# Reordered super-block loads with one load semaphore per block, and a new row order and FB bank packing for the diagonal units

A Trainium2 kernel in raw Bass, reviewed for correctness before it was run.

## The reference

~~~python
import numpy as np
import jax
import jax.numpy as jnp
def _softmax(x, axis=-1):
    return jax.nn.softmax(x, axis=axis)
def _gelu(x):
    return jax.nn.gelu(x, approximate=True)
def _silu(x):
    return jax.nn.silu(x)
def _sigmoid(x):
    return jax.nn.sigmoid(x)
def _layernorm(x, axis=-1, eps=1e-05):
    m = jnp.mean(x, axis=axis, keepdims=True)
    v = jnp.var(x, axis=axis, keepdims=True)
    return (x - m) / jnp.sqrt(v + eps)
def _scatter_add(tgt, idx, src, axis=0):
    return tgt.at[idx].add(src)
def _segment_sum(src, seg, n):
    return jax.ops.segment_sum(src, seg, n)
kernel_name = 'mk_adj_resnorm_d1_adj_r2_4c9645'
def setup_inputs(seed: int=0):
    np.random.seed(seed)
    _w = jnp.asarray
    def _rec_inputs():
        import jax
        import jax.numpy as jnp
        _gk = jax.random.key(seed)
        x = -0.000929 + 1 * jax.random.normal(jax.random.fold_in(_gk, 1), (8, 2048, 64), jnp.float32)
        _w = (1.0 + jnp.arange(2048, dtype=jnp.float32)) ** (-0.5)
        _w = _w / _w.mean()
        _pij = jnp.clip(0.0078125 * _w[:, None] * _w[None, :], 0.0, 1.0)
        _a = jax.random.uniform(jax.random.fold_in(_gk, 2), (8, 2048, 2048)) < _pij
        _a = jnp.logical_or(_a, jnp.eye(2048, dtype=bool))
        _af = _a.astype(jnp.float32)
        _af = _af * jax.random.uniform(jax.random.fold_in(_gk, 3), (8, 2048, 2048), jnp.float32, 0.05, 1)
        adj = _af
        return (x, adj)
    x, adj = _rec_inputs()
    def _L0_gnn_setup():
        import jax, jax.numpy as jnp
        import numpy as np
        B, N, C, R = (4, 2048, 64, 16)
        EPS = 1e-12
        key = jax.random.key(seed)
        k_x, k_w, k_u = jax.random.split(key, 3)
        x = jax.random.normal(k_x, (B, N, C), dtype=jnp.float32)
        W = jax.random.uniform(k_w, (B, N, N), dtype=jnp.float32)
        U = 0.01 * jax.random.normal(k_u, (N, R), dtype=jnp.float32)
        w_scale = jnp.asarray(1.0, dtype=jnp.float32)
        return {'x': x, 'W': W, 'U': U, 'w_scale': w_scale}
    _L0_gnn_all = _L0_gnn_setup()
    _L0_gnn_in = {k: v for k, v in _L0_gnn_all.items() if k in ('U', 'w_scale')}
    del _L0_gnn_all
    return {'x': x, 'adj': adj, 'L0_gnn_U': _L0_gnn_in['U'], 'L0_gnn_w_scale': _L0_gnn_in['w_scale']}
def reference(x, adj, L0_gnn_U, L0_gnn_w_scale):
    import jax
    import jax.numpy as jnp
    def _L0_gnn_ref(x, W, U, w_scale):
        import jax, jax.numpy as jnp
        import numpy as np
        B, N, C, R = (4, 2048, 64, 16)
        EPS = 1e-12
        Ws = 0.5 * (W + jnp.swapaxes(W, -1, -2))
        A = jax.nn.sigmoid(U @ U.T)
        K = Ws * A[None, :, :]
        deg = jnp.maximum(K.sum(axis=-1), EPS)
        d = jax.lax.rsqrt(deg)
        K = K * d[:, :, None] * d[:, None, :]
        return w_scale * jnp.einsum('bnm,bmc->bnc', K, x)
    x = _layernorm(x + _L0_gnn_ref(x, adj, L0_gnn_U, L0_gnn_w_scale), axis=-1)
    return x
_drawn_inputs = setup_inputs
def setup_inputs(seed=0):
    import zlib
    import numpy as np
    out = dict(_drawn_inputs(seed))
    spreads = {}
    factors = {'L0_gnn_U': 64.0}
    for name, (base, spread) in spreads.items():
        noise = np.random.default_rng([zlib.crc32(name.encode()), seed]).standard_normal(out[name].shape)
        drawn = base * np.exp(spread * noise) if base else spread * noise
        out[name] = jnp.asarray(drawn.astype(out[name].dtype))
    for name, factor in factors.items():
        out[name] = (out[name] * factor).astype(out[name].dtype)
    return out
~~~

## The kernel before

This version passed the check below.

~~~python
import concourse.bass as bass
from concourse import mybir
from contextlib import ExitStack
def adjacency_resnorm_kernel(nc: bass.Bass, x: bass.AP, adj: bass.AP, U: bass.AP, w_scale: bass.AP, out: bass.AP):
    f32 = mybir.dt.float32
    ALU = mybir.AluOpType
    ACT = mybir.ActivationFunctionType
    AX = mybir.AxisListType
    P = 128
    B, N, C = x.shape
    RANK = U.shape[1]
    Q = 32
    W = P // Q
    T = N // P
    NS = T // W
    CH = W * P
    EPS_DEG = 1e-12
    EPS_LN = 1e-5
    UNITS = [(I, S) for S in range(NS) for I in range(S + 1)]
    UNITS[0:2] = [UNITS[1], UNITS[0]]
    SUPERS = [sb for I, S in UNITS for sb in ([(S, I), (I, S)] if I < S else [(S, S)])]
    NU, NSB = len(UNITS), len(SUPERS)
    ROWS = [(u, I, S, t, W if I < S else W - t) for u, (I, S) in enumerate(UNITS) for t in range(W)]
    NR = len(ROWS)
    PE_TURNS = [n for n, (_, I, S, _, _) in enumerate(ROWS) if I == S]
    POOL_JOINS = [n for n, (_, I, S, t, _) in enumerate(ROWS) if I < S and t in (1, 3)]
    DVE_JOINS = [n for n in range(NR) if n not in POOL_JOINS]
    MIRRORS = [(u, I, S, t, W if I < S else t) for u, (I, S) in enumerate(UNITS) for t in range(W) if I < S or t]
    NM, NPT, NPJ, NDJ = len(MIRRORS), len(PE_TURNS), len(POOL_JOINS), len(DVE_JOINS)
    def up_to(rows, n):
        return sum(r < n for r in rows)
    MIRRORS_AT = [[] for _ in range(NR + 1)]
    for m, (u, _, _, t, _) in enumerate(MIRRORS):
        MIRRORS_AT[min(W * (u + 1) + t + 1, NR)].append(m)
    EARLY, LAST_PAIR = 4, 26
    PAIRS_AT = [[] for _ in range(NR + 1)]
    late = [(k, h) for k in range(EARLY, NSB) for h in range(2)]
    PAIRS_AT[0] = [(k, h) for k in range(EARLY) for h in range(2)]
    for q, pair in enumerate(late):
        PAIRS_AT[1 + q * LAST_PAIR // len(late)].append(pair)
    PE_FINAL = 28
    ACT_COPY, ACT_HALF, ACT_ROOT = 20, 21, 31
    DVE_SCALE, DVE_MEANS, DVE_SQUARES, DVE_RSTD = 30, 34, 36, 38
    POOL_ADD_X, POOL_CENTRE, POOL_FINISH = 31, 35, 39
    a_at = [P * sum(ROWS[r][4] for r in range(n)) for n in range(NR + 1)]
    ctx = ExitStack()
    with ctx:
        def sb(name, shape):
            return ctx.enter_context(nc.sbuf_tensor(name, shape, f32))
        def sem(name):
            return ctx.enter_context(nc.semaphore(name))
        K = sb("K", [P, NS, NS, W, CH])
        E = sb("E", [P, W, CH])
        sums = sb("sums", [P, 2, CH])
        A = sb("A", [P, a_at[NR]])
        Z = sb("Z", [P, T, C])
        H = sb("H", [P, T, C])
        YT = sb("YT", [P, 2, CH])
        T1 = YT[:, :, :].rearrange("p h m -> p (h m)").rearrange("p (t c) -> p t c", c=C)
        UT = K[:, NS - 1, NS - 1, :, :].rearrange("p t m -> p (t m)")
        U4 = K[:, NS - 1, 0, :, :].rearrange("p t m -> p (t m)")
        ident = sb("ident", [P, P])
        u_in = sums[:, 0, 0:T * RANK].rearrange("p (t r) -> p t r", r=RANK)
        deg_parts = sb("deg_parts", [P, T, NS + 1])
        deg = sb("deg", [P, T])
        deg_c = sb("deg_c", [P, T])
        deg_root = sb("deg_root", [P, T])
        dinv = sb("dinv", [P, NS, W])
        ws = sb("ws", [P, 1])
        ws_half = sb("ws_half", [P, 1])
        s_out = sb("s_out", [P, T])
        total = sb("total", [P, T])
        mean = sb("mean", [P, T])
        sq_sum = sb("sq_sum", [P, T])
        std = sb("std", [P, T])
        rstd = sb("rstd", [P, T])
        eps_ln = sb("eps_ln", [P, 1])
        Y = ctx.enter_context(nc.psum_tensor("Y", [P, NS, CH], f32))
        FB = ctx.enter_context(nc.psum_tensor("FB", [P, 2, CH], f32))
        MB = ctx.enter_context(nc.psum_tensor("MB", [P, 2, CH], f32))
        YN = Y[:, :, :].rearrange("p s (t c) -> p (s t) c", c=P)
        def in_order(row):
            return row.rearrange("p (a t y) -> p t a y", a=W, t=W)
        def in_blocks(row):
            return row.rearrange("p (t a y) -> p t a y", a=W, t=W)
        def block_of(row, t):
            return row[:, P * t:P * (t + 1)]
        w_loaded = [sem(f"w_loaded{u}") for u in range(NU)]
        z_loaded = sem("z_loaded")
        h_loaded = sem("h_loaded")
        u_loaded = sem("u_loaded")
        ws_loaded = sem("ws_loaded")
        const_made = sem("const_made")
        u4_made = sem("u4_made")
        ut_turned = sem("ut_turned")
        ut_made = sem("ut_made")
        logits_made = sem("logits_made")
        a_made = sem("a_made")
        e_made = sem("e_made")
        pe_turned = sem("pe_turned")
        dve_turned = sem("dve_turned")
        add_done = sem("add_done")
        dve_joined = sem("dve_joined")
        pool_joined = sem("pool_joined")
        row_summed = sem("row_summed")
        mirror_done = sem("mirror_done")
        copy_done = sem("copy_done")
        deg_step = sem("deg_step")
        root_done = sem("root_done")
        ws_made = sem("ws_made")
        z_ready = sem("z_ready")
        scale_step = sem("scale_step")
        super_done = sem("super_done")
        yt_copied = sem("yt_copied")
        y_turned = sem("y_turned")
        half_copied = sem("half_copied")
        h_step = sem("h_step")
        hp_step = sem("hp_step")
        std_done = sem("std_done")
        out_stored = sem("out_stored")
        DEG_STEPS, H_STEPS, HP_STEPS, CONSTS, SCALE_STEPS = 3, 6, 4, 5, W * W
        x_v = x.rearrange("b (s a t y) c -> b s a y t c", a=W, t=W, y=Q)
        xn_v = x.rearrange("b (t p) c -> b p t c", p=P)
        out_v = out.rearrange("b (t p) c -> b p t c", p=P)
        adj_v = adj.rearrange("b (s a t y) m -> b s a y t m", a=W, t=W, y=Q)
        adj_g = adj.rearrange("b (s g y) m -> b s y g m", g=W * W, y=Q)
        def by_node(v, t0=0, t1=T):
            return v[:, t0:t1].unsqueeze(2).broadcast_to([P, t1 - t0, C])
        def bank_free(engine, b, n):
            before = (n - 2) % NR
            if n < 2 and isinstance(b, int):
                return
            if before in DVE_JOINS:
                engine.wait_ge(dve_joined, b * NDJ + (up_to(DVE_JOINS, n - 1) if n >= 2 else n - 1))
            else:
                engine.wait_ge(add_done, b * NR + n - 1)
        block = ctx.enter_context(nc.Block())
        @block.sync
        def _(sp):
            for s in range(NS):
                for a in range(W):
                    sp.dma_start(u_in[Q * a:Q * (a + 1), W * s:W * (s + 1), :],
                                 U.rearrange("(s a t y) r -> s a y t r", a=W, t=W, y=Q)[s, a]).then_inc(u_loaded, 16)
            def load_super(b, r, c):
                u = UNITS.index((min(r, c), max(r, c)))
                place = K[:, r, c, :, :]
                for a in reversed(range(W)):
                    part = slice(Q * a, Q * (a + 1))
                    if r > c:
                        sp.dma_start(place[part, :, :].rearrange("y t m -> y (t m)").rearrange("y (g m) -> y g m", m=P),
                                     adj_g[b, r, :, :, CH * c + P * a:CH * c + P * (a + 1)]).then_inc(w_loaded[u], 16)
                    else:
                        sp.dma_start(place[part, :, :],
                                     adj_v[b, r, a, :, :, CH * c:CH * (c + 1)]).then_inc(w_loaded[u], 16)
            def load_z(b):
                for s in range(NS):
                    for a in range(W):
                        sp.dma_start(Z[Q * a:Q * (a + 1), W * s:W * (s + 1), :], x_v[b, s, a]).then_inc(z_loaded, 16)
            def load_h(b):
                sp.dma_start(H[:, :, :], xn_v[b]).then_inc(h_loaded, 16)
            def store(b):
                sp.wait_ge(hp_step, b * HP_STEPS + 4)
                sp.dma_start(out_v[b], H[:, :, :]).then_inc(out_stored, 16)
            def batch(b, stores):
                for k in range(NSB):
                    sp.wait_ge(super_done, (b - 1) * NSB + k + 1)
                    load_super(b, *SUPERS[k])
                    if stores and k == 4:
                        store(b - 2)
                    if k == 8:
                        if stores:
                            sp.wait_ge(out_stored, (b - 1) * 16)
                        load_h(b - 1)
                load_z(b)
            for k in range(NSB):
                if SUPERS[k] == (NS - 1, 0):
                    sp.wait_ge(ut_turned, NS)
                if SUPERS[k] == (NS - 1, NS - 1):
                    sp.wait_ge(logits_made, NU)
                load_super(0, *SUPERS[k])
                if k == 3:
                    load_z(0)
            sp.dma_start(ws[:, :], w_scale.broadcast_to([P, 1])).then_inc(ws_loaded, 16)
            batch(1, False)
            with sp.Fori(2, B) as b:
                batch(b, True)
            store(B - 2)
            sp.wait_ge(out_stored, (B - 1) * 16)
            load_h(B - 1)
            store(B - 1)
            sp.wait_ge(out_stored, 16 * B)
        @block.gpsimd
        def _(pool):
            pool.memset(ident[:, :], 0.0).then_inc(const_made, 1)
            pool.memset(U4, 0.0).then_inc(const_made, 1)
            pool.memset(deg_parts[:, :, :], 0.0).then_inc(const_made, 1)
            pool.memset(eps_ln[:, :], EPS_LN).then_inc(const_made, 1)
            pool.wait_ge(const_made, 4)
            pool.affine_select(out=ident[:, :], in_=ident[:, :], compare_op=ALU.not_equal, fill=1.0, base=0,
                               pattern=[[-1, P]], channel_multiplier=1).then_inc(const_made, 1)
            def join(b, n, first):
                u, I, S, t, w = ROWS[n]
                if first:
                    pool.wait_ge(a_made, n + 1)
                pool.wait_ge(add_done, b * NR + n + 1)
                pool.tensor_tensor(K[:, I, S, t, :], sums[:, up_to(POOL_JOINS, n) % 2, :], A[:, a_at[n]:a_at[n + 1]], ALU.mult).then_inc(pool_joined, 1)
            def add_x(b):
                pool.wait_ge(h_step, b * H_STEPS + 2)
                pool.wait_ge(h_loaded, b * 16 + 16)
                pool.tensor_tensor(H[:, :, :], H[:, :, :], T1, ALU.add).then_inc(hp_step, 1)
            def centre(b):
                pool.wait_ge(h_step, b * H_STEPS + 4)
                pool.tensor_tensor(H[:, :, :], H[:, :, :], by_node(mean), ALU.subtract).then_inc(hp_step, 1)
                pool.wait_ge(hp_step, b * HP_STEPS + 2)
                pool.tensor_tensor(T1, H[:, :, :], H[:, :, :], ALU.mult).then_inc(hp_step, 1)
            def finish(b):
                pool.wait_ge(h_step, b * H_STEPS + 6)
                pool.tensor_tensor(H[:, :, :], H[:, :, :], by_node(rstd), ALU.mult).then_inc(hp_step, 1)
            def batch(b, first):
                for n in range(NR):
                    if n in POOL_JOINS:
                        join(b, n, first)
                    if not first and n == POOL_ADD_X:
                        add_x(b - 1)
                    if not first and n == POOL_CENTRE:
                        centre(b - 1)
                    if not first and n == POOL_FINISH:
                        finish(b - 1)
            batch(0, True)
            with pool.Fori(1, B) as b:
                batch(b, False)
            add_x(B - 1)
            centre(B - 1)
            finish(B - 1)
        @block.scalar
        def _(act):
            for c in range(NS):
                act.wait_ge(ut_turned, c + 1)
                act.activation(UT[:, CH * c:CH * (c + 1)], Y[:, c, :], ACT.Copy).then_inc(ut_made, 1)
            def sigmoids(u):
                act.wait_ge(logits_made, u + 1)
                for n in range(W * u, W * (u + 1)):
                    act.activation(A[:, a_at[n]:a_at[n + 1]], Y[:, n % W, 0:P * ROWS[n][4]],
                                   ACT.Sigmoid).then_inc(a_made, 1)
            def sum_row(b, n):
                _, I, S, t, _ = ROWS[n]
                act.wait_ge(pool_joined, b * NPJ + up_to(POOL_JOINS, n) + 1)
                act.activation(K[:, I, S, t, :], K[:, I, S, t, :], ACT.Copy,
                               accum_out=deg_parts[:, W * I + t, S:S + 1]).then_inc(row_summed, 1)
            def order(b, S):
                u = UNITS.index((S, S))
                act.wait_ge(w_loaded[u], (b + 1) * 16 * W)
                before = (UNITS.index((S - 1, S - 1)) if S else UNITS.index((NS - 1, NS - 1))) + 1
                if S or not isinstance(b, int):
                    act.wait_ge(add_done, (b if S else b - 1) * NR + W * before)
                for t in range(W):
                    act.activation(E[:, t, :].rearrange("p (t a y) -> p t a y", a=W, t=W), in_order(K[:, S, S, t, :]),
                                   ACT.Copy).then_inc(e_made, 1)
            def copy_mirror(b, m):
                _, I, S, t, w = MIRRORS[m]
                act.wait_ge(mirror_done, b * NM + m + 1)
                if I < S:
                    act.activation(K[:, S, I, t, :], MB[:, m % 2, :], ACT.Copy,
                                   accum_out=deg_parts[:, W * S + t, I:I + 1]).then_inc(copy_done, 1)
                else:
                    act.activation(K[:, S, S, t, 0:P * t], MB[:, m % 2, 0:P * t], ACT.Copy,
                                   accum_out=deg_parts[:, W * S + t, NS:NS + 1]).then_inc(copy_done, 1)
            def copy_products(b):
                act.wait_ge(super_done, b * NSB + NSB)
                for c in range(NS):
                    if c >= 2:
                        act.wait_ge(y_turned, b * NS + c - 1)
                    act.activation(YT[:, c % 2, :].rearrange("p (a t y) -> p a t y", a=W, t=W),
                                   Y[:, c, :].rearrange("p (t a y) -> p a t y", a=W, t=W), ACT.Copy).then_inc(yt_copied, 1)
            def copy_half(b):
                act.wait_ge(y_turned, b * NS + NS)
                act.activation(T1, YN[:, :, C:2 * C], ACT.Copy).then_inc(half_copied, 1)
            def deviation(b):
                act.wait_ge(h_step, b * H_STEPS + 5)
                act.activation(std[:, :], sq_sum[:, :], ACT.Sqrt, bias=eps_ln[:, 0:1],
                               scale=1.0 / C).then_inc(std_done, 1)
            def batch(b, first):
                if first:
                    sigmoids(0)
                    sigmoids(1)
                for m in range(NM):
                    u = MIRRORS[m][0]
                    if m == 0:
                        order(b, 0)
                    if m == 0 or MIRRORS[m - 1][0] < u:
                        if first and u + 2 < NU:
                            sigmoids(u + 2)
                        for n in POOL_JOINS:
                            if ROWS[n][0] == u:
                                sum_row(b, n)
                    copy_mirror(b, m)
                    if m + 1 < NM and MIRRORS[m + 1][0] > u and u + 2 < NU and UNITS[u + 2][0] == UNITS[u + 2][1]:
                        order(b, UNITS[u + 2][1])
                    if not first and m == ACT_COPY:
                        copy_products(b - 1)
                    if not first and m == ACT_HALF:
                        copy_half(b - 1)
                    if not first and m == ACT_ROOT:
                        deviation(b - 1)
                act.wait_ge(deg_step, b * DEG_STEPS + 2)
                act.activation(deg_root[:, :], deg_c[:, :], ACT.Sqrt).then_inc(root_done, 1)
            act.wait_ge(const_made, CONSTS)
            batch(0, True)
            with act.Fori(1, B) as b:
                batch(b, False)
            copy_products(B - 1)
            copy_half(B - 1)
            deviation(B - 1)
        @block.vector
        def _(dve):
            dve.wait_ge(u_loaded, 16 * NS * W)
            dve.wait_ge(const_made, CONSTS)
            for q in range(W):
                dve.tensor_copy(U4.rearrange("p (t q r) -> p t q r", t=T, q=W)[:, :, q, 0:RANK],
                                u_in).then_inc(u4_made, 1)
            def turn(b, n):
                u, I, S, t, _ = ROWS[n]
                if t == 0:
                    dve.wait_ge(w_loaded[u], (b + 1) * 16 * 2 * W)
                bank_free(dve, b, n)
                squares = K[:, S, I, :, :].rearrange("p a (g t x) -> p a g t x", g=W, t=W)[:, :, :, t, :]
                dve.transpose(FB[:, n % 2, :].rearrange("p (t a y) -> p a t y", a=W, t=W),
                              squares).then_inc(dve_turned, 1)
            def add(b, n):
                _, I, S, t, w = ROWS[n]
                bank = FB[:, n % 2, 0:P * w]
                if I == S:
                    dve.wait_ge(pe_turned, b * NPT + up_to(PE_TURNS, n) + 1)
                    dve.tensor_tensor(bank, bank, E[:, t, P * t:CH], ALU.add).then_inc(add_done, 1)
                else:
                    dve.wait_ge(dve_turned, b * (NR - NPT) + n - up_to(PE_TURNS, n) + 1)
                    if n in POOL_JOINS:
                        q = up_to(POOL_JOINS, n)
                        if q >= 2 or not isinstance(b, int):
                            dve.wait_ge(pool_joined, b * NPJ + q - 1)
                        goal = in_blocks(sums[:, q % 2, :])
                    else:
                        goal = in_blocks(bank)
                    dve.tensor_tensor(goal, in_blocks(bank), in_order(K[:, I, S, t, :]), ALU.add).then_inc(add_done, 1)
            def join(b, n, first):
                _, I, S, t, w = ROWS[n]
                if first:
                    dve.wait_ge(a_made, n + 1)
                dve.wait_ge(add_done, b * NR + n + 1)
                dve.tensor_tensor_reduce(out=K[:, I, S, t, CH - P * w:CH], in0=FB[:, n % 2, 0:P * w],
                                         in1=A[:, a_at[n]:a_at[n + 1]], scale=1.0, scalar=0.0,
                                         op0=ALU.mult, op1=ALU.add,
                                         accum_out=deg_parts[:, W * I + t, S:S + 1]).then_inc(dve_joined, 1)
            def scale_products(b):
                dve.wait_ge(half_copied, b + 1)
                dve.tensor_tensor(T1, YN[:, :, 0:C], T1, ALU.add).then_inc(h_step, 1)
                dve.wait_ge(h_step, b * H_STEPS + 1)
                dve.wait_ge(scale_step, b * SCALE_STEPS + SCALE_STEPS)
                dve.tensor_tensor(T1, T1, by_node(s_out), ALU.mult).then_inc(h_step, 1)
            def means(b):
                dve.wait_ge(hp_step, b * HP_STEPS + 1)
                dve.tensor_reduce(total[:, :], H[:, :, :], AX.X, ALU.add).then_inc(h_step, 1)
                dve.wait_ge(h_step, b * H_STEPS + 3)
                dve.tensor_scalar(mean[:, :], total[:, :], 1.0 / C, None, ALU.mult).then_inc(h_step, 1)
            def square_sums(b):
                dve.wait_ge(hp_step, b * HP_STEPS + 3)
                dve.tensor_reduce(sq_sum[:, :], T1, AX.X, ALU.add).then_inc(h_step, 1)
            def inverse_deviation(b):
                dve.wait_ge(std_done, b + 1)
                dve.reciprocal(rstd[:, :], std[:, :]).then_inc(h_step, 1)
            def degrees(b):
                dve.wait_ge(copy_done, b * NM + NM)
                if POOL_JOINS:
                    dve.wait_ge(row_summed, b * NPJ + NPJ)
                dve.wait_ge(dve_joined, b * NDJ + NDJ)
                dve.tensor_reduce(deg[:, :], deg_parts[:, :, :], AX.X, ALU.add).then_inc(deg_step, 1)
                dve.wait_ge(deg_step, b * DEG_STEPS + 1)
                dve.tensor_scalar(deg_c[:, :], deg[:, :], 0.5, EPS_DEG, ALU.mult, ALU.max).then_inc(deg_step, 1)
                dve.wait_ge(root_done, b + 1)
                flat = dinv[:, :, :].rearrange("p s t -> p (s t)")
                dve.reciprocal(flat, deg_root[:, :]).then_inc(deg_step, 1)
                dve.wait_ge(deg_step, b * DEG_STEPS + 3)
                dve.wait_ge(z_loaded, (b + 1) * 16 * NS * W)
                for r in range(NS):
                    t0, t1 = W * r, W * (r + 1)
                    dve.tensor_tensor(Z[:, t0:t1, :], Z[:, t0:t1, :], by_node(flat, t0, t1),
                                      ALU.mult).then_inc(z_ready, 1)
                for a in range(W):
                    for t in range(W):
                        dve.tensor_scalar(s_out[Q * t:Q * (t + 1), a:T:W], dinv[Q * a:Q * (a + 1), :, t],
                                          ws_half[Q * a:Q * (a + 1), 0:1], None, ALU.mult).then_inc(scale_step, 1)
            def batch(b, first):
                for n in range(0, NR, 2):
                    pair = (n, n + 1)
                    for r in pair:
                        if r not in PE_TURNS:
                            turn(b, r)
                    for r in pair:
                        add(b, r)
                    for r in pair:
                        if r in DVE_JOINS:
                            join(b, r, first)
                    if not first and n == DVE_SCALE:
                        scale_products(b - 1)
                    if not first and n == DVE_MEANS:
                        means(b - 1)
                    if not first and n == DVE_SQUARES:
                        square_sums(b - 1)
                    if not first and n == DVE_RSTD:
                        inverse_deviation(b - 1)
                if first:
                    dve.wait_ge(ws_loaded, 16)
                    dve.tensor_scalar(ws_half[:, :], ws[:, :], 0.5, None, ALU.mult).then_inc(ws_made, 1)
                    dve.wait_ge(ws_made, 1)
                degrees(b)
            batch(0, True)
            with dve.Fori(1, B) as b:
                batch(b, False)
            scale_products(B - 1)
            means(B - 1)
            square_sums(B - 1)
            inverse_deviation(B - 1)
        @block.tensor
        def _(pe):
            pe.wait_ge(const_made, CONSTS)
            pe.wait_ge(u4_made, W)
            for t in range(T):
                last = pe.transpose(block_of(Y[:, t // W, :], t % W), U4[:, P * t:P * (t + 1)], ident[:, :])
                if t % W == W - 1:
                    last.then_inc(ut_turned, 1)
            def logits(u):
                if u == 0:
                    pe.wait_ge(ut_made, NS)
                else:
                    pe.wait_ge(a_made, W * u)
                for n in range(W * u, W * (u + 1)):
                    _, I, S, t, w = ROWS[n]
                    part = slice(Q * t, Q * t + RANK)
                    left = block_of(UT[part, CH * I:CH * (I + 1)], t)
                    right = UT[part, CH * (S + 1) - P * w:CH * (S + 1)]
                    last = pe.matmul(Y[:, t, 0:P * w], left, right, start=True, stop=True)
                last.then_inc(logits_made, 1)
            def turn(b, n):
                u, _, S, t, w = ROWS[n]
                if t == 0:
                    pe.wait_ge(e_made, (b * NS + S + 1) * W)
                bank_free(pe, b, n)
                for k in range(w):
                    last = pe.transpose(block_of(FB[:, n % 2, :], k), block_of(E[:, t + k, :], t), ident[:, :])
                last.then_inc(pe_turned, 1)
            def mirror(b, m):
                u, I, S, t, w = MIRRORS[m]
                rows_end = W * u + (W if I < S else t)
                pe.wait_ge(dve_joined, b * NDJ + up_to(DVE_JOINS, rows_end))
                if up_to(POOL_JOINS, rows_end):
                    pe.wait_ge(row_summed, b * NPJ + up_to(POOL_JOINS, rows_end))
                if m >= 2 or not isinstance(b, int):
                    pe.wait_ge(copy_done, b * NM + m - 1)
                for k in range(w):
                    last = pe.transpose(block_of(MB[:, m % 2, :], k), block_of(K[:, I, S, k, :], t), ident[:, :])
                last.then_inc(mirror_done, 1)
            def product_pair(b, k, h):
                r, c = SUPERS[k]
                visits = [q for q, (_, cc) in enumerate(SUPERS) if cc == c]
                if h == 0:
                    pe.wait_ge(z_ready, b * NS + r + 1)
                for t in (2 * h, 2 * h + 1):
                    half = slice(C * (t % 2), C * (t % 2) + C)
                    last = pe.matmul(Y[half, c, :], Z[:, W * r + t, :], K[:, r, c, t, :],
                                     start=(k == visits[0] and h == 0), stop=(k == visits[-1] and h == 1))
                if h == 1:
                    last.then_inc(super_done, 1)
            def turn_products(b):
                for c in range(NS):
                    pe.wait_ge(yt_copied, b * NS + c + 1)
                    for t in range(W):
                        last = pe.transpose(YN[:, W * c + t, :], YT[:, c % 2, P * t:P * (t + 1)], ident[:, :])
                    last.then_inc(y_turned, 1)
            def batch(b, first):
                for n in range(NR + 1):
                    if not first:
                        for k, h in PAIRS_AT[n]:
                            product_pair(b - 1, k, h)
                    if first and n % W == 0 and n // W + 1 < NU:
                        logits(n // W + 1)
                    for m in MIRRORS_AT[n]:
                        mirror(b, m)
                    if n in PE_TURNS:
                        turn(b, n)
                    if not first and n == PE_FINAL:
                        turn_products(b - 1)
            logits(0)
            batch(0, True)
            with pe.Fori(1, B) as b:
                batch(b, False)
            for k in range(NSB):
                for h in range(2):
                    product_pair(B - 1, k, h)
            turn_products(B - 1)
_INS = ["x", "adj", "L0_gnn_U", "L0_gnn_w_scale"]
def kernel(**inputs):
    import numpy as _np
    import concourse.bacc as _bacc
    from concourse import mybir as _mybir
    from concourse.bass_utils import run_bass_kernel_spmd as _run
    nc = _bacc.Bacc("TRN2", target_bir_lowering=False, num_devices=1, dynamic_dma_scratch_size=1024)
    arrays, args = {}, []
    for name in _INS:
        a = _np.ascontiguousarray(inputs[name])
        if a.ndim == 0:
            a = a.reshape(1)
        arrays[f"in_{name}"] = a
        args.append(nc.dram_tensor(f"in_{name}", a.shape, _mybir.dt.from_np(a.dtype), kind="ExternalInput").ap())
    shape = tuple(inputs["x"].shape)
    args.append(nc.dram_tensor("out_0", shape, _mybir.dt.float32, kind="ExternalOutput").ap())
    adjacency_resnorm_kernel(nc, *args)
    r = _run(nc, [arrays], core_ids=[0])
    return r.results[0]["out_0"]
~~~

## The change

The change loads the diagonal super-blocks (2,2) and (3,3) earlier and gives every super-block its own load semaphore, so the transpose of the lower block can start before the upper block has landed. Diagonal units now run their rows in the order 0, 1, 3, 2. Row 3 (one block wide) sits in the free last quarter of the bank that row 1 uses, so TensorE can turn both without waiting for that bank a second time. The E reordering for the last diagonal unit moves one unit earlier, to match the earlier load.

~~~diff
--- before.py
+++ after.py
@@ -17,19 +17,25 @@
     EPS_DEG = 1e-12
     EPS_LN = 1e-5
     UNITS = [(I, S) for S in range(NS) for I in range(S + 1)]
     UNITS[0:2] = [UNITS[1], UNITS[0]]
-    SUPERS = [sb for I, S in UNITS for sb in ([(S, I), (I, S)] if I < S else [(S, S)])]
+    SUPERS = [(1, 0), (0, 1), (0, 0), (1, 1)]
+    for S in range(2, NS):
+        SUPERS += [(S, 0), (0, S)] + [(S, S)] * (S < NS - 0)
+        SUPERS += [sb for I in range(1, S) for sb in ((S, I), (I, S))] + [(S, S)] * (S >= NS - 0)
     NU, NSB = len(UNITS), len(SUPERS)
-    ROWS = [(u, I, S, t, W if I < S else W - t) for u, (I, S) in enumerate(UNITS) for t in range(W)]
+    ROWS = [(u, I, S, t, W if I < S else W - t, CH - P if I == S and t == W - 1 else 0)
+            for u, (I, S) in enumerate(UNITS) for t in (range(W) if I < S else (0, 1, 3, 2))]
     NR = len(ROWS)
-    PE_TURNS = [n for n, (_, I, S, _, _) in enumerate(ROWS) if I == S]
-    POOL_JOINS = [n for n, (_, I, S, t, _) in enumerate(ROWS) if I < S and t in (1, 3)]
+    ODD_BANK = [ROWS[n][3] % 2 for n in range(NR)]
+    PE_TURNS = [n for n, (_, I, S, _, _, _) in enumerate(ROWS) if I == S]
+    POOL_JOINS = [n for n, (_, I, S, t, _, _) in enumerate(ROWS) if I < S and t in (1, 3)]
     DVE_JOINS = [n for n in range(NR) if n not in POOL_JOINS]
     MIRRORS = [(u, I, S, t, W if I < S else t) for u, (I, S) in enumerate(UNITS) for t in range(W) if I < S or t]
     NM, NPT, NPJ, NDJ = len(MIRRORS), len(PE_TURNS), len(POOL_JOINS), len(DVE_JOINS)
     def up_to(rows, n):
         return sum(r < n for r in rows)
+    ORDER_AFTER = {3: 1, 13: 2, 24: 3}
     MIRRORS_AT = [[] for _ in range(NR + 1)]
     for m, (u, _, _, t, _) in enumerate(MIRRORS):
         MIRRORS_AT[min(W * (u + 1) + t + 1, NR)].append(m)
     EARLY, LAST_PAIR = 4, 26
@@ -40,9 +46,11 @@
         PAIRS_AT[1 + q * LAST_PAIR // len(late)].append(pair)
     PE_FINAL = 28
     ACT_COPY, ACT_HALF, ACT_ROOT = 20, 21, 31
     DVE_SCALE, DVE_MEANS, DVE_SQUARES, DVE_RSTD = 30, 34, 36, 38
-    POOL_ADD_X, POOL_CENTRE, POOL_FINISH = 31, 35, 39
+    POOL_ADD_X = 31
+    POOL_CENTRE = 35
+    POOL_FINISH = 39
     a_at = [P * sum(ROWS[r][4] for r in range(n)) for n in range(NR + 1)]
     ctx = ExitStack()
     with ctx:
         def sb(name, shape):
@@ -84,9 +92,9 @@
         def in_blocks(row):
             return row.rearrange("p (t a y) -> p t a y", a=W, t=W)
         def block_of(row, t):
             return row[:, P * t:P * (t + 1)]
-        w_loaded = [sem(f"w_loaded{u}") for u in range(NU)]
+        w_loaded = {(r, c): sem(f"w_loaded{r}{c}") for r, c in SUPERS}
         z_loaded = sem("z_loaded")
         h_loaded = sem("h_loaded")
         u_loaded = sem("u_loaded")
         ws_loaded = sem("ws_loaded")
@@ -126,33 +134,33 @@
         adj_g = adj.rearrange("b (s g y) m -> b s y g m", g=W * W, y=Q)
         def by_node(v, t0=0, t1=T):
             return v[:, t0:t1].unsqueeze(2).broadcast_to([P, t1 - t0, C])
         def bank_free(engine, b, n):
-            before = (n - 2) % NR
-            if n < 2 and isinstance(b, int):
+            before = next(r for r in range(n - 1, n - W - 1, -1) if ODD_BANK[r % NR] == ODD_BANK[n])
+            if before < 0 and isinstance(b, int):
                 return
-            if before in DVE_JOINS:
-                engine.wait_ge(dve_joined, b * NDJ + (up_to(DVE_JOINS, n - 1) if n >= 2 else n - 1))
+            if before % NR in DVE_JOINS:
+                done = up_to(DVE_JOINS, before + 1) if before >= 0 else up_to(DVE_JOINS, before + NR + 1) - NDJ
+                engine.wait_ge(dve_joined, b * NDJ + done)
             else:
-                engine.wait_ge(add_done, b * NR + n - 1)
+                engine.wait_ge(add_done, b * NR + before + 1)
         block = ctx.enter_context(nc.Block())
         @block.sync
         def _(sp):
             for s in range(NS):
                 for a in range(W):
                     sp.dma_start(u_in[Q * a:Q * (a + 1), W * s:W * (s + 1), :],
                                  U.rearrange("(s a t y) r -> s a y t r", a=W, t=W, y=Q)[s, a]).then_inc(u_loaded, 16)
             def load_super(b, r, c):
-                u = UNITS.index((min(r, c), max(r, c)))
                 place = K[:, r, c, :, :]
                 for a in reversed(range(W)):
                     part = slice(Q * a, Q * (a + 1))
                     if r > c:
                         sp.dma_start(place[part, :, :].rearrange("y t m -> y (t m)").rearrange("y (g m) -> y g m", m=P),
-                                     adj_g[b, r, :, :, CH * c + P * a:CH * c + P * (a + 1)]).then_inc(w_loaded[u], 16)
+                                     adj_g[b, r, :, :, CH * c + P * a:CH * c + P * (a + 1)]).then_inc(w_loaded[r, c], 16)
                     else:
                         sp.dma_start(place[part, :, :],
-                                     adj_v[b, r, a, :, :, CH * c:CH * (c + 1)]).then_inc(w_loaded[u], 16)
+                                     adj_v[b, r, a, :, :, CH * c:CH * (c + 1)]).then_inc(w_loaded[r, c], 16)
             def load_z(b):
                 for s in range(NS):
                     for a in range(W):
                         sp.dma_start(Z[Q * a:Q * (a + 1), W * s:W * (s + 1), :], x_v[b, s, a]).then_inc(z_loaded, 16)
@@ -198,9 +206,9 @@
             pool.wait_ge(const_made, 4)
             pool.affine_select(out=ident[:, :], in_=ident[:, :], compare_op=ALU.not_equal, fill=1.0, base=0,
                                pattern=[[-1, P]], channel_multiplier=1).then_inc(const_made, 1)
             def join(b, n, first):
-                u, I, S, t, w = ROWS[n]
+                u, I, S, t, w, at = ROWS[n]
                 if first:
                     pool.wait_ge(a_made, n + 1)
                 pool.wait_ge(add_done, b * NR + n + 1)
                 pool.tensor_tensor(K[:, I, S, t, :], sums[:, up_to(POOL_JOINS, n) % 2, :], A[:, a_at[n]:a_at[n + 1]], ALU.mult).then_inc(pool_joined, 1)
@@ -239,18 +247,17 @@
                 act.activation(UT[:, CH * c:CH * (c + 1)], Y[:, c, :], ACT.Copy).then_inc(ut_made, 1)
             def sigmoids(u):
                 act.wait_ge(logits_made, u + 1)
                 for n in range(W * u, W * (u + 1)):
-                    act.activation(A[:, a_at[n]:a_at[n + 1]], Y[:, n % W, 0:P * ROWS[n][4]],
+                    act.activation(A[:, a_at[n]:a_at[n + 1]], Y[:, ROWS[n][3], 0:P * ROWS[n][4]],
                                    ACT.Sigmoid).then_inc(a_made, 1)
             def sum_row(b, n):
-                _, I, S, t, _ = ROWS[n]
+                _, I, S, t, _, _ = ROWS[n]
                 act.wait_ge(pool_joined, b * NPJ + up_to(POOL_JOINS, n) + 1)
                 act.activation(K[:, I, S, t, :], K[:, I, S, t, :], ACT.Copy,
                                accum_out=deg_parts[:, W * I + t, S:S + 1]).then_inc(row_summed, 1)
             def order(b, S):
-                u = UNITS.index((S, S))
-                act.wait_ge(w_loaded[u], (b + 1) * 16 * W)
+                act.wait_ge(w_loaded[S, S], (b + 1) * 16 * W)
                 before = (UNITS.index((S - 1, S - 1)) if S else UNITS.index((NS - 1, NS - 1))) + 1
                 if S or not isinstance(b, int):
                     act.wait_ge(add_done, (b if S else b - 1) * NR + W * before)
                 for t in range(W):
@@ -293,10 +300,10 @@
                         for n in POOL_JOINS:
                             if ROWS[n][0] == u:
                                 sum_row(b, n)
                     copy_mirror(b, m)
-                    if m + 1 < NM and MIRRORS[m + 1][0] > u and u + 2 < NU and UNITS[u + 2][0] == UNITS[u + 2][1]:
-                        order(b, UNITS[u + 2][1])
+                    if m in ORDER_AFTER:
+                        order(b, ORDER_AFTER[m])
                     if not first and m == ACT_COPY:
                         copy_products(b - 1)
                     if not first and m == ACT_HALF:
                         copy_half(b - 1)
@@ -318,22 +325,24 @@
             for q in range(W):
                 dve.tensor_copy(U4.rearrange("p (t q r) -> p t q r", t=T, q=W)[:, :, q, 0:RANK],
                                 u_in).then_inc(u4_made, 1)
             def turn(b, n):
-                u, I, S, t, _ = ROWS[n]
+                u, I, S, t, _, _ = ROWS[n]
                 if t == 0:
-                    dve.wait_ge(w_loaded[u], (b + 1) * 16 * 2 * W)
+                    dve.wait_ge(w_loaded[S, I], (b + 1) * 16 * W)
                 bank_free(dve, b, n)
                 squares = K[:, S, I, :, :].rearrange("p a (g t x) -> p a g t x", g=W, t=W)[:, :, :, t, :]
-                dve.transpose(FB[:, n % 2, :].rearrange("p (t a y) -> p a t y", a=W, t=W),
+                dve.transpose(FB[:, t % 2, :].rearrange("p (t a y) -> p a t y", a=W, t=W),
                               squares).then_inc(dve_turned, 1)
             def add(b, n):
-                _, I, S, t, w = ROWS[n]
-                bank = FB[:, n % 2, 0:P * w]
+                _, I, S, t, w, at = ROWS[n]
+                bank = FB[:, t % 2, at:at + P * w]
                 if I == S:
-                    dve.wait_ge(pe_turned, b * NPT + up_to(PE_TURNS, n) + 1)
+                    dve.wait_ge(pe_turned, b * NPT + up_to(PE_TURNS, n) + (2 if t == 1 else 1))
                     dve.tensor_tensor(bank, bank, E[:, t, P * t:CH], ALU.add).then_inc(add_done, 1)
                 else:
+                    if t == 0:
+                        dve.wait_ge(w_loaded[I, S], (b + 1) * 16 * W)
                     dve.wait_ge(dve_turned, b * (NR - NPT) + n - up_to(PE_TURNS, n) + 1)
                     if n in POOL_JOINS:
                         q = up_to(POOL_JOINS, n)
                         if q >= 2 or not isinstance(b, int):
@@ -342,13 +351,13 @@
                     else:
                         goal = in_blocks(bank)
                     dve.tensor_tensor(goal, in_blocks(bank), in_order(K[:, I, S, t, :]), ALU.add).then_inc(add_done, 1)
             def join(b, n, first):
-                _, I, S, t, w = ROWS[n]
+                _, I, S, t, w, at = ROWS[n]
                 if first:
                     dve.wait_ge(a_made, n + 1)
                 dve.wait_ge(add_done, b * NR + n + 1)
-                dve.tensor_tensor_reduce(out=K[:, I, S, t, CH - P * w:CH], in0=FB[:, n % 2, 0:P * w],
+                dve.tensor_tensor_reduce(out=K[:, I, S, t, CH - P * w:CH], in0=FB[:, t % 2, at:at + P * w],
                                          in1=A[:, a_at[n]:a_at[n + 1]], scale=1.0, scalar=0.0,
                                          op0=ALU.mult, op1=ALU.add,
                                          accum_out=deg_parts[:, W * I + t, S:S + 1]).then_inc(dve_joined, 1)
             def scale_products(b):
@@ -433,25 +442,27 @@
                     pe.wait_ge(ut_made, NS)
                 else:
                     pe.wait_ge(a_made, W * u)
                 for n in range(W * u, W * (u + 1)):
-                    _, I, S, t, w = ROWS[n]
+                    _, I, S, t, w, _ = ROWS[n]
                     part = slice(Q * t, Q * t + RANK)
                     left = block_of(UT[part, CH * I:CH * (I + 1)], t)
                     right = UT[part, CH * (S + 1) - P * w:CH * (S + 1)]
                     last = pe.matmul(Y[:, t, 0:P * w], left, right, start=True, stop=True)
                 last.then_inc(logits_made, 1)
             def turn(b, n):
-                u, _, S, t, w = ROWS[n]
+                u, _, S, t, w, at = ROWS[n]
                 if t == 0:
                     pe.wait_ge(e_made, (b * NS + S + 1) * W)
-                bank_free(pe, b, n)
+                if t < W - 1:
+                    bank_free(pe, b, n)
                 for k in range(w):
-                    last = pe.transpose(block_of(FB[:, n % 2, :], k), block_of(E[:, t + k, :], t), ident[:, :])
-                last.then_inc(pe_turned, 1)
+                    last = pe.transpose(block_of(FB[:, t % 2, at:CH], k), block_of(E[:, t + k, :], t), ident[:, :])
+                if t != 1:
+                    last.then_inc(pe_turned, 2 if t == W - 1 else 1)
             def mirror(b, m):
                 u, I, S, t, w = MIRRORS[m]
-                rows_end = W * u + (W if I < S else t)
+                rows_end = W * u + (t if I == S and t < W - 1 else W)
                 pe.wait_ge(dve_joined, b * NDJ + up_to(DVE_JOINS, rows_end))
                 if up_to(POOL_JOINS, rows_end):
                     pe.wait_ge(row_summed, b * NPJ + up_to(POOL_JOINS, rows_end))
                 if m >= 2 or not isinstance(b, int):
~~~

## The check

The check is the build for the chip, then a run in the instruction-level simulator with its race detector on. The run must end, and the outputs must be finite and agree with the reference within bounds. The ways it can end:

A. it passes
B. a data race: two accesses to the same memory (SBUF, PSUM or DRAM) that nothing orders, a PSUM bank conflict among them
C. a semaphore race: a wait that different increments can meet, or an increment or clear that is not ordered with a wait and can change what the wait sees
D. deadlock or hang: instructions wait on each other for ever, whether the build finds the cycle, the simulator stops, or the run times out
E. NaN or inf turns up in an output or on the way
F. wrong values: finite, but they differ from the reference by more than the check allows
G. a read of memory that was never written or still holds another tile's data, or an access out of bounds
H. the build refuses the kernel: no space, an operand or instruction that the hardware rules do not allow, or a check of the builder such as low-precision accumulation
I. the chip stops the program with an error

## The review, before the run

**FB banks, diagonal units.** Rows t=1 and t=3 share bank 1.
- Row 1 takes columns 0:384 and row 3 takes 384:512 (`at = CH - P`).
- TensorE skips `bank_free` for t=3, but t=1 has just waited on the same in-order engine.
- VectorE must not touch bank 1 until both are written. From a unit base, `pe_turned` goes +1 (t=0), nothing (t=1), +2 (t=3), +1 (t=2).
- The adds wait for base+1, base+3, base+3 and base+4. The four waits match, and the total per unit stays 4, so `b * NPT` holds.
- t=2 reuses bank 0 behind the join of t=0.

**`bank_free` search.** `ODD_BANK` is 0,1,0,1 off the diagonal and 0,1,1,0 on it.
- After a diagonal unit, the next t=0 finds n-1 and the next t=1 finds n-3, which is the old t=3. Joins run in row order, so t=1's join is covered too.
- Across a batch, n=0 finds -1, giving `b*NDJ + 0`. n=1 finds -2, giving `b*NDJ - 1`. Both are right.
- Pool rows fall to `add_done`, which counts in row order.

**Deadlock from the later t=1 add.** It now needs turn 4u+2, which sits behind two mirror slots of unit u-1.
- Those slots need joins already issued, ScalarE's row sums and copies up to m-2.
- The tightest case is unit 9. Turn 38 sits behind mirror 30, which needs copies through 28. ScalarE blocks in `deviation` only after copy 31, so there is no cycle.

**First-batch load order.** (3,3) holds UT and is now k=11, so SP stops at `sp.wait_ge(logits_made, NU)` with (3,1), (1,3), (3,2) and (2,3) still unloaded.
- `logits(9)` runs at TensorE n=32, before mirror 24. It needs `a_made` 36, so `sigmoids(8)`, issued at m=21.
- TensorE needs only mirrors through 23, that is unit 6, whose blocks (3,0) and (0,3) are k=9 and 10.
- `order(0, 3)` comes after copy 24, so it cannot block that path.

**Steady-state loads.** The product of k=11 is at n=17, and `order(b, 3)` follows mirror 24 at n=32. The last product (k=15) is at n=25, before unit 8's rows are needed. Products stay in SUPERS order, so `super_done` still releases the matching block. `visits` is derived from SUPERS, so start and stop flags follow the new order.

**Load semaphores.** Each receives 4 × 16 per batch and is waited at `(b + 1) * 16 * W`. K[S,I] is waited for in `turn`, K[I,S] in `add` before its first read, and K[S,S] in `order`. The next increments come only after `super_done`, which follows `z_ready` and so all those waits. There are 48 semaphores in all.

**E reuse.** `order` waits for all four adds of the previous diagonal unit. Their last wait, base+4, covers every turn that reads E. Orders still run S=0,1,2,3, so the `e_made` counts hold.

**Mirrors.** t=1 needs row 0, and t=2 needs rows 0 and 1. t=3 needs row 2, now last in the unit, and `rows_end` becomes W there. Correct.

**Shapes.** All ROWS unpackings take six fields. MIRRORS still has five. `sigmoids` and `logits` both index Y by t. Join output starts at `CH - P * w`, which equals P*t in the diagonal units. A and K sizes are unchanged.

**Numerics.** Only the fp32 product accumulation order changes.

**Least trusted place:** `last.then_inc(pe_turned, 2 if t == W - 1 else 1)`. Every other compute increment here is 1, and the Trainium skill's front page says compute semaphores go up by 1. `then_inc` takes a count, and no page shows the builder refusing 2, so this stays a residual build risk. Next come the banks shared by rows 1 and 3, closed by the base+3 waits.

Chances: A 78%, B 5%, C 3%, D 4%, E 0.5%, F 2%, G 0.5%, H 6%, I 1%.

Forecast: A

## The result

The version passed the check.

## Which parts matter

Each of these was run through the same check:

- the change without its part at lines 297 to 346 (from `if m + 1 < NM and MIRRORS[m + 1][0] > u and u + 2 < NU and UNITS[u + 2`) of the kernel before: was refused by the build ("ValueError: too many values to unpack (expected 5) /   line 321, in adjacency_resnorm_kernel: @block.vector /   line 423, in _: batch(0, True)")

## Why

**Bank 1 shared by rows 1 and 3 of a diagonal unit.** Row 1 occupies columns 0:384 and row 3 columns 384:512, through `at` = `CH - P`. TensorE skips `bank_free` for row 3, but in its own code order row 1's wait on that bank comes just before.

VectorE must stay out of the bank until both rows are turned. TensorE posts 1 (t=0), 0 (t=1), 2 (t=3), 1 (t=2). The adds wait for base+1, base+3, base+3, base+4 through `(2 if t == 1 else 1)`. The total per unit is 4, so `b * NPT` stays correct.

If row 1 still posted 1 of its own and its add waited for base+2, VectorE could work in bank 1 while TensorE wrote row 3 there. That would be a bank conflict (not run).

Row 3's transpose also leaves row 1's data alone. The Trainium skill's PSUM page says a starting matmul clears a bank's written bits, not its data. The kernel before already packed several transposes into one bank.

**Mirror of row 3.** It reads block 3 of rows 0, 1 and 2, and row 2 is now last. `rows_end = W * u + (t if I == S and t < W - 1 else W)` waits for all four rows. The old expression would have counted rows 0, 1 and 3, leaving row 2's join out of this wait (not run).

**Bank search.** After a diagonal unit, the next t=0 finds n-1 and the next t=1 finds n-3. Keeping `n - 2` would have named rows in the wrong banks: for n=8 it names row 6, which sits in bank 1 (not run).

**Sigmoid index.** `Y[:, ROWS[n][3], ...]` matches `logits`, which writes bank t. With `n % W`, rows 3 and 2 would have swapped banks and given wrong values (not run).

**First-batch load order.** (3,3) overlays UT, so SP waits at `sp.wait_ge(logits_made, NU)` before k=11. TensorE issues `logits(9)` at n=32. Ahead of it in TensorE's code are mirrors 21 to 23 of unit 6, which need (3,0) and (0,3). Those are k=9 and k=10, ahead of SP's wait.

If (3,3) stood before (0,3), SP would stop at (3,3) with (0,3) still behind it. TensorE would stop at mirror 21 (n=29) with `logits(9)` behind it. SP would wait for TensorE, and TensorE, through VectorE's joins, for SP (not run).

**Order of E.** `ORDER_AFTER` places `order(b, 3)` after copy 24. ScalarE's `sigmoids(8)` comes earlier, at mirror 21, so `logits(9)` can run. With key 20, ScalarE would wait for (3,3) ahead of `sigmoids(8)`. SP, stopped before that load, would wait for `logits(9)`, and TensorE, stopped ahead of it at mirror 21, for unit 6's `row_summed`, which ScalarE posts only after that `order`: a cycle (not run). E itself is safe, because `order` waits for every add of the previous diagonal unit.

**Load semaphores.** Each block gets 4 × 16 per batch. `turn` waits for the lower block and `add` for the upper one before its first read. The next loads follow `super_done`.

**What the runs decide.** The full change passed. Leaving out the part from line 297 to 346 failed in the build with "too many values to unpack (expected 5)". This shows that a place which unpacks a row of `ROWS` into five names must change with the tuple. It never reached the simulator, so it says nothing about the new waits or the place of `order`. The cycles and races above come from reading.

## On a chip

The simulator pass does not show that a chip behaves the same with the increment of 2 in `last.then_inc(pe_turned, 2 if t == W - 1 else 1)`. The Trainium skill's front page, "Trainium Kernel Development and Optimization", gives 1 as the step for compute semaphores. No chip run is shown.

## The review in hindsight

The forecast was right. The deciding step was the count "The adds wait for base+1, base+3, base+3 and base+4", set against increments of 1, 0, 2 and 1. It closed both the bank conflict and the semaphore total. The second was placing `logits(9)` at n=32 against SP's stop at k=11, which closed the first-batch deadlock with numbers.

The doubt about the increment of 2 was fairly stated as a build risk, and the pass settled it for the build.

Two gaps remain. The review never said why row 3's transposes may start in a bank that already holds row 1's finished data. The answer is that a start clears written bits, not data. The deadlock check named unit 9 as tightest without counting units 1, 2 and 5. They hold: for unit 5, mirrors 14 and 15 sit at n=21 and n=22 and need copies only through 13 and the joins and row sums of unit 4, none of which waits for unit 5. Neither gap changed the result.

## What to carry to other kernels

When a table of tuples gains a field, change every place that unpacks it: the run with one part left out was refused by the build at such a place. When two results share a PSUM bank, check that the reader of the first cannot overlap the writer of the second, since the Trainium skill's PSUM page treats disjoint columns of one bank and quadrant as still colliding. When rows are reordered, recheck every wait that counts rows, because a prefix of the new order can cover different rows.
